# A change to a kernel

A Trainium2 kernel in Tile for eight cores. Each change is traced through the code before it is run; then its result is given, and at the end why.

## The inputs

From the reference program:

~~~python
kernel_name = 'mk_adj_resnorm_d2_adj_r2_3d3980'
~~~

The reference program's inputs, by name, type and shape, before any split over the cores:

~~~text
x: bfloat16 [64, 128, 128]
adj: bfloat16 [128, 128]
L0_gnn_W: bfloat16 [128, 384]
L1_gnn_Wg0: bfloat16 [128, 128]
L1_gnn_bg0: bfloat16 [128]
L1_gnn_Wg1: bfloat16 [128, 128]
L1_gnn_bg1: bfloat16 [128]
L1_gnn_Wih: bfloat16 [4, 512, 128]
L1_gnn_Whh: bfloat16 [4, 512, 128]
L1_gnn_bih: bfloat16 [4, 512]
L1_gnn_bhh: bfloat16 [4, 512]
~~~

## The kernel

This version passes the check below.

~~~python
import math
import concourse.bass as bass
from concourse import mybir
from concourse.libnrt import PhysicalAddress, get_dma_mask_from_physical, logical_to_physical_core_id
from concourse.masks import make_identity
BF = mybir.dt.bfloat16
F32 = mybir.dt.float32
ALU = mybir.AluOpType
ACTF = mybir.ActivationFunctionType
AX = mybir.AxisListType
ENG = mybir.EngineType
GATE = [1, 0, 3, 2]
CLOCK = (1 / 1.2, 1 / 1.95)
TICK, TICK_AT, TICK_COLS = 3413.0, 1600.0, 3060.0
LAT = {"PE": 210, "ACT": 170, "DVE": 140, "POOL": 120, "SP": 2100, "Q": 0}
NBANK = 8
SLACK = 40.0
LAYOUT = ([(0, 2), (2, 2), (4, 2), (6, 2)], [(0, 4), (4, 4)], [(0, 2), (2, 2), (4, 2), (6, 2)])
STAGGER = 2000.0
WARM = 4
PART = 2
def input_shard_spec():
    return {"x": (("core_a", "core_b", "hbm"), None, None)}
def a_ps(n):
    return n / 1.2 + 51
def a_sb(n):
    return n / 1.2 + 93
def d1(n):
    return (66 + n) / 0.96
def d2(n):
    return (66 + n / 2) / 0.96
class Op:
    def __init__(self, name, alts, fn, deps=(), banks=0, frees=(), after=0.0, tail=0.0):
        self.name, self.alts, self.fn = name, alts, fn
        self.deps = [d for d in deps if d is not None]
        self.banks, self.frees, self.after, self.tail = banks, list(frees), after, tail
        self.users, self.got, self.tiles = [], [], []
        self.cols, self.part, self.wire = 0, 1.0, 0.0
        self.act_deps = []
        for d in self.deps:
            d.users.append(self)
def arrange(ops):
    for op in reversed(ops):
        dur = min(op.alts.values()) + op.cols * CLOCK[1]
        lat = LAT[min(op.alts, key=op.alts.get)]
        op.crit = dur + op.tail + op.wire + max((u.crit + lat for u in op.users), default=0)
    for op in ops:
        op.rank = op.crit + op.bias
    free = dict.fromkeys(LAT, 0.0)
    free["ACT"] = 2300.0
    bank_free = [0.0] * NBANK
    ticks = {}
    def pe_time(op, s):
        k = int((s - TICK_AT) // TICK)
        return op.alts["PE"] + op.cols * CLOCK[ticks.get(k - 1, 0) >= TICK_COLS]
    for op in ops:
        op.nread, op.readers, op.freed = {}, {}, {}
    for op in ops:
        for owner, k in op.frees:
            owner.nread[k] = owner.nread.get(k, 0) + 1
    todo = {op: len(op.deps) for op in ops}
    ready = [op for op in ops if not op.deps]
    end = {}
    plan = []
    while ready:
        avail = sorted(t for t in bank_free if t is not None)
        best = {}
        for op in ready:
            if op.banks > len(avail):
                continue
            r0 = max(op.after, avail[op.banks - 1] if op.banks else 0.0)
            for e in op.alts:
                r = r0
                for d in op.deps:
                    t, de = end[d]
                    if not (de == e == "PE"):
                        t += LAT[de]
                    if t + op.wire > r:
                        r = t + op.wire
                best.setdefault(e, []).append((max(r, free[e]), op))
        pick = None
        for e, cands in best.items():
            t0 = min(c[0] for c in cands) + SLACK
            s, op = max((c for c in cands if c[0] <= t0), key=lambda c: c[1].rank)
            dur = pe_time(op, s) if e == "PE" else op.alts[e]
            late = 0
            if len(op.alts) > 1:
                late = int(min(max(free[x], s) + d for x, d in op.alts.items() if x != e) < s + dur)
            key = (s, late)
            if pick is None or key < pick[0]:
                pick = (key, e, s, dur, op)
        key, e, s, dur, op = pick
        free[e] = s + dur
        end[op] = (s + dur, e)
        op.dur = dur
        if e == "PE":
            k = int((s + dur / 2 - TICK_AT) // TICK)
            ticks[k] = ticks.get(k, 0) + op.cols * op.part
        if op.banks:
            op.readers, op.freed = {}, {}
            order = sorted((t, b) for b, t in enumerate(bank_free) if t is not None)[:op.banks]
            op.got = [b for _, b in order]
            for b in op.got:
                bank_free[b] = None
        for owner, k in op.frees:
            b = owner.got[k]
            owner.readers[k] = owner.readers.get(k, owner.nread[k]) - 1
            owner.freed[k] = max(owner.freed.get(k, 0.0), s + dur + LAT[e])
            if not owner.readers[k]:
                bank_free[b] = owner.freed[k]
        ready.remove(op)
        for u in op.users:
            todo[u] -= 1
            if not todo[u]:
                ready.append(u)
        plan.append((s, e, op))
    assert len(plan) == len(ops)
    plan.sort(key=lambda x: x[0])
    return plan
def kernel(tc, ins, outs):
    nc = tc.nc
    P = 128
    AB, NP = 2, 4
    SB = PART
    NS = 8 // SB
    GROUPS, EARLY, LATE = LAYOUT
    NG = len(GROUPS)
    x, adj, W = ins["x"], ins["adj"], ins["L0_gnn_W"]
    Wg0, bg0 = ins["L1_gnn_Wg0"], ins["L1_gnn_bg0"]
    Wg1, bg1 = ins["L1_gnn_Wg1"], ins["L1_gnn_bg1"]
    Wih, Whh = ins["L1_gnn_Wih"], ins["L1_gnn_Whh"]
    bih, bhh = ins["L1_gnn_bih"], ins["L1_gnn_bhh"]
    out = outs[0]
    sc = 1.0 / math.sqrt(32.0)
    AP_ = AB * P
    def flat(ap):
        return ap.rearrange("p a b -> p (a b)")
    def over_b(ap, n=AB):
        return ap.unsqueeze(1).to_broadcast([P, n, P])
    with (
        tc.sbuf_pool(name="const", bufs=1) as cp,
        tc.tile_pool(name="dr", bufs=1, space=bass.MemoryType.DRAM) as dp,
        tc.psum_pool(name="ps", bufs=1) as pp,
        tc.manual_schedule(),
    ):
        count = [0]
        def sb(shape, dt=BF, name="t"):
            count[0] += 1
            return cp.tile(shape, dt, name=f"{name}_{count[0]}")
        xt = [sb([P, AB, P], name="x") for i in range(NP)]
        adj_sb, W_sb = sb([P, P], name="adj"), sb([P, 384], name="W")
        wg0, wg1 = sb([P, P], name="wg0"), sb([P, P], name="wg1")
        b0r, b1r = sb([P, P], name="b0r"), sb([P, P], name="b1r")
        bias8 = sb([P, 4, P], name="bias8")
        xT = sb([P, 8, P], name="xT")
        wihT, whhT = sb([P, 4, 4, P], name="wihT"), sb([P, 3, 4, P], name="whhT")
        def load_t(dst, src):
            nc.sync.dma_start_transpose(dst.rearrange("p a b -> p (a b)").unsqueeze(1), src)
        for b in (0, 4):
            load_t(xT[:, b:b + 4], x[b:b + 4].rearrange("b t f -> (b t) f"))
        nc.scalar.dma_start(out=adj_sb[:], in_=adj[:, :])
        ident = sb([P, P], name="ident")
        make_identity(nc, ident[:])
        nc.gpsimd.dma_start(out=W_sb[:], in_=W[:, :])
        one = sb([P, 1], F32, name="one")
        nc.vector.memset(one[:], 1.0)
        warm_src = sb([P, 512], name="warm_src")
        nc.vector.memset(warm_src[:], 0.0)
        junk = sb([P, 1], F32, name="junk")
        nc.scalar.activation(junk[:], one[:], ACTF.Exp)
        for t in (b0r, b1r):
            nc.vector.memset(t[:], 0.0)
        nc.vector.memset(flat(bias8[:]), 0.0)
        onec = sb([P, 1], name="onec")
        nc.vector.memset(onec[:], 1.0)
        mhalf = sb([P, 4], F32, name="mhalf")
        nc.vector.memset(mhalf[:], -0.5)
        rs, rsb = sb([P, P], name="rs"), sb([P, AB, P], name="rsb")
        nc.vector.memset(rs[:], 0.0)
        nc.vector.memset(flat(rsb[:]), 0.0)
        NM = 4 * SB
        mTp = [sb([P, P], name="mTp") for s in range(NS)]
        for t in mTp:
            nc.vector.memset(t[:], 0.0)
        vaug = [sb([P, AB, 4, 33], name="vaug") for i in range(NP)]
        for v in vaug:
            nc.gpsimd.memset(v[:, :, :, 32:33], 1.0)
        msel = sb([P, NM, P], name="msel")
        nc.gpsimd.tensor_scalar(msel[:], ident[:, 0:NM].unsqueeze(2).to_broadcast([P, NM, P]), -1.0, 0.0, ALU.mult, ALU.add)
        e8 = sb([P, 4], name="e8")
        nc.vector.tensor_add(e8[:], ident[:, 0:4], ident[:, 4:8])
        eg = sb([P, 4], name="eg")
        for c in range(4):
            nc.vector.tensor_copy(eg[:, c:c + 1], e8[:, GATE[c]:GATE[c] + 1])
        for i in range(NP):
            nc.gpsimd.dma_start(out=xt[i][:], in_=x[AB * i:AB * i + AB].rearrange("b t f -> t b f"))
        load_t(wihT[:, 0:2].rearrange("p a c r -> p (a c) r"), Wih[0:2].rearrange("a r k -> (a r) k"))
        nc.sync.dma_start(out=b0r[0:1], in_=bg0[:].unsqueeze(0))
        nc.sync.dma_start(out=b1r[0:1], in_=bg1[:].unsqueeze(0))
        nc.sync.dma_start(out=bias8[0:4], in_=bih[:, :].rearrange("p (g h) -> g p h", g=4))
        nc.sync.dma_start(out=bias8[4:8], in_=bhh[:, :].rearrange("p (g h) -> g p h", g=4))
        nc.sync.dma_start(out=wg0[:], in_=Wg0[:, :])
        nc.sync.dma_start(out=wg1[:], in_=Wg1[:, :])
        load_t(whhT[:, 0:2].rearrange("p a c r -> p (a c) r"), Whh[1:3].rearrange("a r k -> (a r) k"))
        load_t(wihT[:, 2:4].rearrange("p a c r -> p (a c) r"), Wih[2:4].rearrange("a r k -> (a r) k"))
        load_t(whhT[:, 2], Whh[3])
        warm = pp.tile([P, 512], F32, name="warm", offset=7 * 2048)
        for _ in range(3):
            nc.tensor.matmul(warm[:], warm_src[:, 0:P], warm_src[:], start=True, stop=True)
        mb, adjT, mbT = sb([P, P], name="mb"), sb([P, P], name="adjT"), sb([P, P], name="mbT")
        qkT = [sb([P, 2, SB, P], name="qkT") for s in range(NS)]
        PT = [sb([P, 4, SB, P], name="PT") for s in range(NS)]
        mx = [sb([P, 4, SB], name="mx") for s in range(NS)]
        x1 = [sb([P, AB, P], name="x1") for i in range(NP)]
        x1w = [sb([P, 4, P], name="x1w") for _ in EARLY]
        hT = sb([P, 8, P], name="hT")
        ops = []
        now = [0.0]
        def op(name, alts, fn, deps=(), **kw):
            cols = alts.pop("cols", 0)
            part = alts.pop("part", 1.0)
            o = Op(name, alts, fn, deps, **kw)
            o.cols, o.part, o.bias = cols, part, now[0]
            ops.append(o)
            return o
        def pe(cols, extra=0, part=1.0):
            return {"PE": extra, "cols": cols, "part": part}
        def psum(o, k=0):
            return o.tiles[k]
        def copy(e, dst, src):
            (nc.scalar.copy if e == "ACT" else nc.vector.tensor_copy)(dst, src)
        def relu(e, dst, src):
            if e == "ACT":
                nc.scalar.activation(dst, src, ACTF.Relu)
            else:
                nc.vector.tensor_relu(dst, src)
        def both(n):
            return {"ACT": a_ps(n), "DVE": d1(n)}
        T0 = 2500.0
        XT = [3200.0, 3200.0, 4400.0, 4400.0]
        o_mb = op("mb", {"DVE": 102}, lambda e: nc.vector.tensor_scalar(mb[:], adj_sb[:], 0.0, -1e30, ALU.is_equal, ALU.mult), after=T0 + 300)
        o_adjp = op("adjp", pe(128), lambda e: nc.tensor.transpose(psum(o_adjp)[:].bitcast(BF)[:, 0:P], adj_sb[:], ident[:]), banks=1, after=T0 + 300)
        o_adjT = op("adjT", both(P), lambda e: copy(e, adjT[:], psum(o_adjp)[:].bitcast(BF)[:, 0:P]), [o_adjp], frees=[(o_adjp, 0)])
        o_mbT = op("mbT", {"DVE": 102}, lambda e: nc.vector.tensor_scalar(mbT[:], adjT[:], 0.0, -1e30, ALU.is_equal, ALU.mult), [o_adjT])
        o_rp = op("rp", pe(128), lambda e: nc.tensor.matmul(psum(o_rp)[0:1, 0:P], onec[:], adjT[:], start=True, stop=True), [o_adjT], banks=1)
        o_rs = op("rs", both(P), lambda e: copy(e, rs[0:1], psum(o_rp)[0:1, 0:P]), [o_rp], frees=[(o_rp, 0)])
        o_rsb = op("rsb", both(AP_), lambda e: copy(e, rsb[0:1], psum(o_rp)[0:1, 0:P].unsqueeze(1).to_broadcast([1, AB, P])), [o_rp], frees=[(o_rp, 0)])
        def project(i):
            s, q = divmod(i * AB, SB)
            def qk(e):
                for k in range(2):
                    nc.tensor.matmul(psum(o_qk)[:, AP_ * k:AP_ * k + AP_], W_sb[:, P * k:P * k + P], flat(xT[:, AB * i:AB * i + AB]), start=(k == 0), stop=(k == 1), skip_group_check=True)
            def vp(e):
                for b in range(AB):
                    nc.tensor.matmul(psum(o_vp)[:, P * b:P * b + P], xT[:, AB * i + b], W_sb[:, 256:384], start=(b == 0), stop=(b == AB - 1), skip_group_check=True)
            o_qk = op(f"qk{i}", pe(2 * AP_), qk, banks=1, after=XT[i])
            o_q = [op(f"qkT{i}{k}", both(AP_), lambda e, k=k: copy(e, qkT[s][:, k, q:q + AB], psum(o_qk)[:, AP_ * k:AP_ * k + AP_].rearrange("p (b t) -> p b t", b=AB)), [o_qk]) for k in range(2)]
            for o in o_q:
                o.frees = [(o_qk, 0)]
            o_vp = op(f"vp{i}", pe(AP_), vp, banks=1, after=XT[i])
            o_v = op(f"vaug{i}", both(AP_), lambda e: copy(e, vaug[i][:, :, :, 0:32], psum(o_vp)[:, 0:AP_].rearrange("p (b h d) -> p b h d", b=AB, h=4)), [o_vp], frees=[(o_vp, 0)])
            return o_q, o_v
        def scores(s, k, deps):
            def masks(e, h):
                nc.tensor.matmul(psum(o_m[h])[:, 0:SB * P], ident[:], over_b((mb if k == 0 else mbT)[:], SB), start=True, stop=False, skip_group_check=True)
            def fn(e):
                for b in range(SB):
                    for h in range(4):
                        r = slice(32 * h, 32 * h + 32)
                        nc.tensor.matmul(psum(o_m[h])[:, P * b:P * b + P], qkT[s][r, k, b], qkT[s][r, 1 - k, b], start=False, stop=(k == 0 and b == SB - 1), skip_group_check=True)
            o_m = []
            for h in range(4):
                o_m.append(op(f"M{s}{k}{h}", pe(SB * P), lambda e, h=h: masks(e, h), deps[:2], banks=1))
            return o_m, op(f"S{s}{k}", pe(SB * P, 220, 0.25), fn, o_m + deps[2:])
        def attend(s, qs, sig_after):
            o_s, o_sq = scores(s, 0, [o_mb, None] + qs)
            maxes = []
            for h in range(4):
                def mxf(e, h=h):
                    nc.vector.reduce_max(mx[s][:, h], psum(o_s[h])[:, 0:SB * P].rearrange("p (b t) -> p b t", b=SB), AX.X)
                maxes.append(op(f"max{s}{h}", {"DVE": d1(SB * P)}, mxf, [o_sq], frees=[(o_s[h], 0)]))
            o_mt = op(f"mt{s}", pe(128), lambda e: nc.tensor.transpose(psum(o_mt)[:].bitcast(BF)[0:NM, 0:P], flat(mx[s][:]), ident[:]), maxes, banks=1)
            o_m = op(f"mTp{s}", {"DVE": 131, "ACT": 158}, lambda e: copy(e, mTp[s][0:NM], psum(o_mt)[:].bitcast(BF)[0:NM, 0:P]), [o_mt], frees=[(o_mt, 0)])
            o_t, o_tq = scores(s, 1, [o_mbT, None] + qs)
            exps = []
            for h in range(4):
                def nm(e, h=h):
                    for b in range(SB):
                        nc.tensor.matmul(psum(o_t[h])[:, P * b:P * b + P], msel[:, SB * h + b], mTp[s][:], start=False, stop=(b == SB - 1), skip_group_check=True)
                o_n = op(f"nm{s}{h}", pe(SB * P), nm, [o_m, o_tq], after=6500.0)
                exps.append(op(f"exp{s}{h}", {"ACT": a_ps(SB * P)}, lambda e, h=h: nc.scalar.activation(flat(PT[s][:, h]), psum(o_t[h])[:, 0:SB * P], ACTF.Exp, scale=sc), [o_n], frees=[(o_t[h], 0)]))
            return exps
        per = SB // AB
        qv, exps = [], []
        for s in range(NS):
            now[0] = STAGGER * per * (NS - s)
            qv += [project(i) for i in range(per * s, per * s + per)]
            exps.append(attend(s, [o for q in qv[per * s:] for o in q[0]], None))
        now[0] = 0.0
        o_table = op("table", {"ACT": 1380}, lambda e: nc.scalar.activation(junk[:], one[:], ACTF.Sigmoid), [o for e in exps for o in e])
        now[0] = -1e6
        for k in range(WARM):
            o_k = op(f"warm{k}", pe(256), None, after=1600.0 + 100 * k, banks=1)
            o_k.fn = lambda e, o_k=o_k: nc.tensor.matmul(psum(o_k)[:, 0:256], warm_src[:, 0:P], warm_src[:, 0:256], start=True, stop=True)
            o_k.frees = [(o_k, 0)]
        now[0] = 0.0
        def body(i):
            now[0] = STAGGER * (NP - i)
            s, q0 = divmod(i * AB, SB)
            def pv(e):
                for b in range(AB):
                    for h in range(4):
                        o = b * 132 + h * 33
                        nc.tensor.matmul(psum(o_pv)[:, o:o + 33], PT[s][:, h, q0 + b], vaug[i][:, b, h], start=(b == 0 and h == 0), stop=(b == AB - 1 and h == 3), skip_group_check=True)
            rec = sb([P, 4 * AB], F32, name="rec")
            att, y = sb([P, AB, 4, 32], name="att"), sb([P, AB, P], name="y")
            st, mv = sb([P, AB, 6], F32, name="st"), sb([P, AB, 2], F32, name="mv")
            ve, rstd = sb([P, AB], F32, name="ve"), sb([P, AB], F32, name="rstd")
            nm_, nbi = sb([P, AB], F32, name="nm"), sb([P, AB], F32, name="nb")
            def pvv():
                return psum(o_pv)[:, 0:AB * 132].rearrange("p (c d) -> p c d", d=33)
            def bn(e):
                for b in range(AB):
                    nc.vector.bn_stats(st[:, b], y[:, b])
            def aggr(e):
                for b in range(AB):
                    nc.vector.bn_aggr(mv[:, b], st[:, b])
            def rst(e):
                nc.gpsimd.tensor_scalar_add(ve[:], mv[:, :, 1], 1e-5)
                nc.gpsimd.tensor_tensor(rstd[:], ve[:], mhalf[:, 0:AB], ALU.pow)
            def nbias(e):
                nc.gpsimd.tensor_scalar(nm_[:], mv[:, :, 0], -1.0, 0.0, ALU.mult, ALU.add)
                nc.gpsimd.tensor_tensor(nbi[:], nm_[:], rstd[:], ALU.mult)
            def apply(e):
                for b in range(AB):
                    if e == "ACT":
                        nc.scalar.activation(x1[i][:, b], y[:, b], ACTF.Identity, scale=rstd[:, b:b + 1], bias=nbi[:, b:b + 1])
                        continue
                    nc.vector.tensor_scalar(x1[i][:, b], y[:, b], mv[:, b, 0:1], rstd[:, b:b + 1], ALU.subtract, ALU.mult)
            o_pv = op(f"pv{i}", {"PE": 230}, pv, exps[s] + [qv[i][1]], banks=1)
            o_rec = op(f"rec{i}", {"DVE": 115}, lambda e: nc.vector.reciprocal(rec[:], pvv()[:, :, 32]), [o_pv])
            o_att = op(f"att{i}", {"DVE": 335}, lambda e: nc.vector.tensor_tensor(att[:].rearrange("p b h d -> p (b h) d"), pvv()[:, :, 0:32], rec[:].unsqueeze(2).to_broadcast([P, 4 * AB, 32]), ALU.mult), [o_rec], frees=[(o_pv, 0)])
            o_y = op(f"y{i}", {"DVE": 202}, lambda e: nc.vector.tensor_tensor(flat(y[:]), att[:].rearrange("p b h d -> p (b h d)"), flat(xt[i][:]), ALU.add), [o_att])
            o_bn = op(f"bn{i}", {"DVE": 404}, bn, [o_y])
            o_ag = op(f"ag{i}", {"DVE": 150}, aggr, [o_bn])
            o_r = op(f"rstd{i}", {"POOL": 950}, rst, [o_ag])
            o_nb = op(f"nb{i}", {"POOL": 450}, nbias, [o_r])
            o_x1 = op(f"x1_{i}", {"ACT": 600}, apply, [o_r, o_nb])
            o_x1.act_deps = [o_nb]
            xd = dp.tile([AB, P, P], BF, name=f"xd{i}")
            o_d = op(f"xd{i}", {"SP": 60}, lambda e: nc.sync.dma_start(out=xd[:].rearrange("b t f -> t b f"), in_=x1[i][:]), [o_x1])
            o_w = []
            for f, (b0, nb) in enumerate(EARLY):
                lo, hi = max(b0, AB * i), min(b0 + nb, AB * i + AB)
                if lo < hi:
                    def wr(e, f=f, b0=b0, lo=lo, hi=hi):
                        nc.sync.dma_start(out=x1w[f][32 * (lo - b0):32 * (hi - b0)], in_=xd[lo - AB * i:hi - AB * i].rearrange("b (k j) f -> (b k) j f", j=4))
                    o_w.append(op(f"x1w{i}{f}", {"SP": 60}, wr, [o_d]))
            def z(e):
                for b in range(AB):
                    nc.tensor.matmul(psum(o_z)[:, P * b:P * b + P], x1[i][:, b], adjT[:], start=(b == 0), stop=(b == AB - 1), skip_group_check=True)
            zT, h1, z2T = sb([P, AB, P], name="zT"), sb([P, AB, P], name="h1"), sb([P, AB, P], name="z2T")
            def u(e):
                nc.tensor.matmul(psum(o_u)[:, 0:AP_], rs[:], over_b(b0r[:]), start=True, stop=False, skip_group_check=True)
                for b in range(AB):
                    nc.tensor.matmul(psum(o_u)[:, P * b:P * b + P], zT[:, b], wg0[:], start=False, stop=(b == AB - 1), skip_group_check=True)
            def z2(e):
                for b in range(AB):
                    nc.tensor.matmul(psum(o_z2)[:, P * b:P * b + P], h1[:, b], adjT[:], start=(b == 0), stop=(b == AB - 1), skip_group_check=True)
            def u2(e):
                nc.tensor.matmul(psum(o_u2)[:, 0:AP_], b1r[:], flat(rsb[:]), start=True, stop=False)
                nc.tensor.matmul(psum(o_u2)[:, 0:AP_], wg1[:], flat(z2T[:]), start=False, stop=True)
            o_z = op(f"z{i}", pe(AP_), z, [o_x1, o_adjT], banks=1)
            o_zT = op(f"zT{i}", both(AP_), lambda e: copy(e, flat(zT[:]), psum(o_z)[:, 0:AP_]), [o_z], frees=[(o_z, 0)])
            o_u = op(f"u{i}", pe(2 * AP_), u, [o_zT, o_rs], banks=1)
            o_h1 = op(f"h1_{i}", both(AP_), lambda e: relu(e, flat(h1[:]), psum(o_u)[:, 0:AP_]), [o_u], frees=[(o_u, 0)])
            o_z2 = op(f"z2_{i}", pe(AP_), z2, [o_h1], banks=1)
            o_z2T = op(f"z2T{i}", both(AP_), lambda e: copy(e, flat(z2T[:]), psum(o_z2)[:, 0:AP_]), [o_z2], frees=[(o_z2, 0)])
            o_u2 = op(f"u2_{i}", pe(2 * AP_), u2, [o_z2T, o_rsb], banks=1)
            o_hT = op(f"hT{i}", both(AP_), lambda e: relu(e, flat(hT[:, AB * i:AB * i + AB]), psum(o_u2)[:, 0:AP_]), [o_u2], frees=[(o_u2, 0)])
            return o_hT, o_w
        bodies = [body(i) for i in range(NP)]
        def cell(g, p, s, xs, shape, hout, h, gc, state, last_write, limit):
            n = math.prod(shape)
            first = h is None
            use = [1, 2, 3] if first else [0, 1, 2, 3]
            per = min(4, 512 // n)
            parts = [use[i:i + per] for i in range(0, len(use), per)]
            nk = len(use)
            def view(t):
                return t.rearrange("p (b n) -> p b n", b=shape[0]) if len(shape) == 2 else t
            def xpart(e):
                for j, gs in enumerate(parts):
                    ps = psum(o_xp, j)
                    k = len(gs)
                    nc.tensor.matmul(ps[:, 0:k * n].rearrange("p (a n) -> p a n", n=n), bias8[:, p], eg[:, gs[0]:gs[0] + k].unsqueeze(2).to_broadcast([P, k, n]), start=True, stop=False, skip_group_check=True)
                    for a, c in enumerate(gs):
                        nc.tensor.matmul(view(ps[:, a * n:a * n + n]), wihT[:, p, GATE[c]], xs, start=False, stop=(first and a == k - 1), skip_group_check=True)
            def hpart(e):
                for j, gs in enumerate(parts):
                    for a, c in enumerate(gs):
                        nc.tensor.matmul(psum(o_xp, j)[:, a * n:a * n + n], whhT[:, p - 1, GATE[c]], h[1][:], start=False, stop=(a == len(gs) - 1), skip_group_check=True)
            o_xp = op(f"X{g}{p}{s}", pe(2 * nk * n), xpart, [limit] + last_write, banks=len(parts))
            dep = o_xp
            if not first:
                dep = op(f"H{g}{p}{s}", pe(nk * n), hpart, [o_xp, h[0]])
            if first:
                gc = sb([P, 2, n], name="gc")
            sg = sb([P, 3, n], name="sg")
            acts = []
            for j, gs in enumerate(parts):
                sig = [c for c in gs if c < 3]
                if sig:
                    o_a = op(f"sg{g}{p}{s}{j}", {"ACT": a_ps(len(sig) * n)}, lambda e, j=j, sig=sig: nc.scalar.activation(flat(sg[:, sig[0]:sig[-1] + 1]), psum(o_xp, j)[:, 0:len(sig) * n], ACTF.Sigmoid), [dep, o_table], frees=[(o_xp, j)])
                    acts.append(o_a)
                if 3 in gs:
                    q = (len(gs) - 1) * n
                    o_a = op(f"tg{g}{p}{s}", {"ACT": a_ps(n)}, lambda e, j=j, q=q: nc.scalar.activation(gc[:, 1], psum(o_xp, j)[:, q:q + n], ACTF.Tanh), [dep, o_table], frees=[(o_xp, j)])
                    acts.append(o_a)
            o_tg = acts[-1]
            gn = sb([P, 2, n], name="gc")
            if first:
                o_c = op(f"c{g}{p}{s}", {"DVE": d2(n)}, lambda e: nc.vector.tensor_tensor(gn[:, 0], sg[:, 1], gc[:, 1], ALU.mult), acts)
            else:
                pr = sb([P, 2, n], name="pr")
                o_pr = op(f"pr{g}{p}{s}", {"DVE": d2(2 * n)}, lambda e: nc.vector.tensor_tensor(flat(pr[:]), flat(sg[:, 0:2]), flat(gc[:]), ALU.mult), acts + [state])
                o_c = op(f"c{g}{p}{s}", {"DVE": d2(n)}, lambda e: nc.vector.tensor_tensor(gn[:, 0], pr[:, 0], pr[:, 1], ALU.add), [o_pr])
            th = sb([P, n], name="th")
            o_th = op(f"th{g}{p}{s}", {"ACT": a_sb(n)}, lambda e: nc.scalar.activation(th[:], gn[:, 0], ACTF.Tanh), [o_c])
            if hout is None:
                hn = sb([P, n], name="hn")
                o_h = op(f"h{g}{p}{s}", {"DVE": d2(n)}, lambda e: nc.vector.tensor_tensor(hn[:], sg[:, 2], th[:], ALU.mult), [o_th])
            else:
                hn = None
                o_h = op(f"h{g}{p}{s}", {"DVE": d1(n)}, lambda e: nc.vector.tensor_tensor(hout, view(sg[:, 2]), view(th[:]), ALU.mult), [o_th])
            return (o_h, hn), gn, o_c, o_tg
        def lstm(g):
            b0, nb = GROUPS[g]
            now[0] = STAGGER * (NP - b0 / AB)
            hv = hT[:, b0:b0 + nb]
            write = [bodies[i][0] for i in range(NP) if AB * i < b0 + nb and b0 < AB * i + AB]
            done = []
            sigs = [None, None]
            for p in range(4):
                w = p + 1
                nw = P // w
                if P % w == 0:
                    fl = hv.rearrange("p b (k j) -> p (b k) j", j=w)
                    cols = [fl[:, :, j] for j in range(w)]
                    shape = [nb * nw]
                else:
                    v = hv[:, :, 0:nw * w].rearrange("p b (k j) -> p b k j", j=w)
                    cols = [v[:, :, :, j] for j in range(w)]
                    shape = [nb, nw]
                h, gc, state = None, None, None
                for s in range(w):
                    h, gc, state, sig = cell(g, p, s, cols[s], shape, cols[s] if s == w - 1 else None, h, gc, state, write, sigs[-2])
                    sigs.append(sig)
                write = [h[0]]
                done.append(h[0])
            return done
        lstms = [lstm(g) for g in range(NG)]
        begun = [False]
        sends = []
        def gather(k, ev, dst):
            sem = cc.sems[k]
            for arm in tc.SwitchCoreId([ENG.Pool, ENG.SP], n=256):
                def phys(rank):
                    return logical_to_physical_core_id(arm.logical - arm.logical % 8 + rank, arm.node_id_4, trn_type="TRN2")
                me, root = arm.logical % 8, phys(0)
                if me:
                    to = PhysicalAddress.from_phys(root)
                    cc.remote_dma(ev[:, me], ev[:, 0], remote_sem=sem, pid=to.pnc, routing_id=to.rid,
                                  dma_engine_mask=get_dma_mask_from_physical(arm.pa.phys, root))
                else:
                    cc.wait_entry_barrier(synchronizes=[ev[:, 1:8]])
                    n = sum(get_dma_mask_from_physical(phys(r), root).bit_count() for r in range(1, 8))
                    cc.wait_inc(sem, n, acquire=[ev[:, 1:8]])
                    nc.sync.dma_start(out=dst, in_=ev[:])
        def finish(b0, nb, j0, nj, layer):
            now[0] = 0.0
            f = [i for i, (a, n) in enumerate(EARLY) if a <= b0 < a + n][0]
            q, rows, kk = 32 * (b0 - EARLY[f][0]), 32 * nb, 32 * EARLY[f][1]
            deps = [lstms[g][layer] for g, (a, n) in enumerate(GROUPS) if a < b0 + nb and b0 < a + n]
            deps += [w for i in range(NP) if AB * i < EARLY[f][0] + EARLY[f][1] and EARLY[f][0] < AB * i + AB for w in bodies[i][1]]
            fl = hT[:, b0:b0 + nb].rearrange("p b (k j) -> p (b k) j", j=4)
            def yp(e):
                ps = psum(o_yp)
                nc.tensor.matmul(ps[0:rows, 0:nj * P], ident[0:kk, q:q + rows], flat(x1w[f][0:kk, j0:j0 + nj]), start=True, stop=False, skip_group_check=True)
                for j in range(nj):
                    nc.tensor.matmul(ps[0:rows, P * j:P * j + P], fl[:, :, j0 + j], ident[:], start=False, stop=(j == nj - 1), skip_group_check=True)
            st, mv = sb([rows, nj, 6], F32, name="st2"), sb([rows, nj, 2], F32, name="mv2")
            ve, rstd = sb([rows, nj], F32, name="ve2"), sb([rows, nj], F32, name="rstd2")
            nm_, nbi = sb([rows, nj], F32, name="nm2"), sb([rows, nj], F32, name="nb2")
            ev = sb([rows, 8, nj * P], name="every")
            k = len(sends)
            sends.append(ev)
            def ag(e):
                for j in range(nj):
                    nc.vector.bn_aggr(mv[:, j], st[:, j])
            def rst(e):
                nc.gpsimd.tensor_scalar_add(ve[:], mv[:, :, 1], 1e-5)
                nc.gpsimd.tensor_tensor(rstd[:], ve[:], mhalf[0:rows, 0:nj], ALU.pow)
            def nbias(e):
                nc.gpsimd.tensor_scalar(nm_[:], mv[:, :, 0], -1.0, 0.0, ALU.mult, ALU.add)
                nc.gpsimd.tensor_tensor(nbi[:], nm_[:], rstd[:], ALU.mult)
            def apply(e, j):
                src = psum(o_yp)[0:rows, P * j:P * j + P]
                if e == "ACT":
                    nc.scalar.activation(ev[:, 0, P * j:P * j + P], src, ACTF.Identity, scale=rstd[:, j:j + 1], bias=nbi[:, j:j + 1])
                else:
                    nc.vector.tensor_scalar(ev[:, 0, P * j:P * j + P], src, mv[:, j, 0:1], rstd[:, j:j + 1], ALU.subtract, ALU.mult)
            o_yp = op(f"yp{b0}{nj}", pe(2 * nj * P, 200 if rows < P else 0), yp, deps, banks=1)
            bns = [op(f"bn2{b0}{nj}{j}", {"DVE": 198}, lambda e, j=j: nc.vector.bn_stats(st[:, j], psum(o_yp)[0:rows, P * j:P * j + P]), [o_yp]) for j in range(nj)]
            o_ag = op(f"ag2{b0}{nj}", {"DVE": 75 * nj}, ag, bns)
            o_r = op(f"rstd2{b0}{nj}", {"POOL": 600 + 200 * nj}, rst, [o_ag])
            o_nb = op(f"nbf{b0}{nj}", {"POOL": 450}, nbias, [o_r])
            aps = [op(f"o{b0}{nj}{j}", {"ACT": 251}, lambda e, j=j: apply(e, j), [o_r, o_nb], frees=[(o_yp, 0)]) for j in range(nj)]
            for o in aps:
                o.act_deps = [o_nb]
            dst = out[:, :, :].rearrange("(r b) (k j) f -> b k r j f", r=8, j=4)[b0:b0 + nb, :, :, j0:j0 + nj].rearrange("b k r j f -> (b k) r (j f)")
            o_s = op(f"send{b0}{nj}", {"POOL": 100}, lambda e: gather(k, ev, dst), aps)
            o_st = op(f"store{b0}{nj}", {"Q": {3: 2185, 1: 1456}[nj] * rows / P + 350}, lambda e: None, [o_s], tail=1100.0)
            o_st.wire = 2500.0
        for b0, nb in EARLY:
            finish(b0, nb, 0, 3, 2)
        for b0, nb in LATE:
            finish(b0, nb, 3, 1, 3)
        plan = arrange(ops)
        def emit(part):
            for start, e, o in part:
                o.tiles = [pp.tile([P, 512], F32, name=f"{o.name}_{j}", offset=2048 * b) for j, b in enumerate(o.got)]
                o.fn(e)
        cut = [o.name for _, _, o in plan].index("table")
        emit(plan[:cut])
        with tc.collective(replica_groups=[list(range(8))], shared_outs=[e[:] for e in sends], sems=len(sends)) as cc:
            emit(plan[cut:])
~~~

## The check

Each version is built for the chip and then run in the instruction-level simulator with its race detector on. The run must end, and the outputs must be finite and agree with the reference within bounds. A version can fail by a data race, a semaphore race, a deadlock, NaN or inf, wrong values, a read of memory that it has not written, or a refusal by the build. The simulator fills memory that was never written with NaN and refuses most reads of bytes that still belong to an earlier tile. Tile gives a tile its slot at its first write; tiles of one tag take their slots in the order in which the code first writes them, while other ready work may be reordered; a deadlock over slots is found when the kernel is built. The race detector takes semaphore waits and drains, with what follows from them, as order. Queue order serves between TensorE's matmuls and transposes, except in the row-tile case below; on another engine it does not order a compute instruction's write after an earlier compute instruction's read, whatever the distance. It also counts as data races, when nothing orders them, two engines on one PSUM bank and 32-partition quadrant, reads included; two matmuls from different row tiles of one tiling mode into one bank and quadrant; and two Pool instructions in which different Q7 cores both read or both write the same 16 partitions, the cores being counted from each operand's start partition. A wait on an engine's compute instruction covers its earlier compute instructions. Most reads of SBUF or PSUM bytes last written under another tensor's name are refused, padding included.

## Change 1, to the kernel above

~~~diff
--- before.py
+++ after.py
@@ -15,7 +15,9 @@
 LAT = {"PE": 210, "ACT": 170, "DVE": 140, "POOL": 120, "SP": 2100, "Q": 0}
 NBANK = 8
 SLACK = 40.0
-LAYOUT = ([(0, 2), (2, 2), (4, 2), (6, 2)], [(0, 4), (4, 4)], [(0, 2), (2, 2), (4, 2), (6, 2)])
+TWOS = [(0, 2), (2, 2), (4, 2), (6, 2)]
+MIX = [(0, 4), (4, 2), (6, 2)]
+LAYOUT = ([TWOS] * 4, [(0, 4), (4, 4)], MIX)
 STAGGER = 2000.0
 WARM = 4
 PART = 2
@@ -124,7 +126,6 @@
     SB = PART
     NS = 8 // SB
     GROUPS, EARLY, LATE = LAYOUT
-    NG = len(GROUPS)
     x, adj, W = ins["x"], ins["adj"], ins["L0_gnn_W"]
     Wg0, bg0 = ins["L1_gnn_Wg0"], ins["L1_gnn_bg0"]
     Wg1, bg1 = ins["L1_gnn_Wg1"], ins["L1_gnn_bg1"]
@@ -178,15 +179,15 @@
         rs, rsb = sb([P, P], name="rs"), sb([P, AB, P], name="rsb")
         nc.vector.memset(rs[:], 0.0)
         nc.vector.memset(flat(rsb[:]), 0.0)
-        NM = 4 * SB
         mTp = [sb([P, P], name="mTp") for s in range(NS)]
-        for t in mTp:
-            nc.vector.memset(t[:], 0.0)
+        mx = sb([P, NS, 4, 32], name="mx")
+        nc.vector.memset(mx[:].rearrange("p s h c -> p (s h c)"), 0.0)
         vaug = [sb([P, AB, 4, 33], name="vaug") for i in range(NP)]
         for v in vaug:
             nc.gpsimd.memset(v[:, :, :, 32:33], 1.0)
-        msel = sb([P, NM, P], name="msel")
-        nc.gpsimd.tensor_scalar(msel[:], ident[:, 0:NM].unsqueeze(2).to_broadcast([P, NM, P]), -1.0, 0.0, ALU.mult, ALU.add)
+        e32, msel = sb([P, SB], name="e32"), sb([P, SB, P], name="msel")
+        nc.vector.tensor_reduce(e32[:], ident[:].rearrange("p (h c) -> p c h", h=4)[:, 0:SB], AX.X, ALU.add)
+        nc.gpsimd.tensor_scalar(msel[:], e32[:].unsqueeze(2).to_broadcast([P, SB, P]), -1.0, 0.0, ALU.mult, ALU.add)
         e8 = sb([P, 4], name="e8")
         nc.vector.tensor_add(e8[:], ident[:, 0:4], ident[:, 4:8])
         eg = sb([P, 4], name="eg")
@@ -210,7 +211,6 @@
         mb, adjT, mbT = sb([P, P], name="mb"), sb([P, P], name="adjT"), sb([P, P], name="mbT")
         qkT = [sb([P, 2, SB, P], name="qkT") for s in range(NS)]
         PT = [sb([P, 4, SB, P], name="PT") for s in range(NS)]
-        mx = [sb([P, 4, SB], name="mx") for s in range(NS)]
         x1 = [sb([P, AB, P], name="x1") for i in range(NP)]
         x1w = [sb([P, 4, P], name="x1w") for _ in EARLY]
         hT = sb([P, 8, P], name="hT")
@@ -271,23 +271,25 @@
             o_m = []
             for h in range(4):
                 o_m.append(op(f"M{s}{k}{h}", pe(SB * P), lambda e, h=h: masks(e, h), deps[:2], banks=1))
-            return o_m, op(f"S{s}{k}", pe(SB * P, 220, 0.25), fn, o_m + deps[2:])
+            return o_m, op(f"S{s}{k}", pe(SB * P, 0, 0.25), fn, o_m + deps[2:])
         def attend(s, qs, sig_after):
             o_s, o_sq = scores(s, 0, [o_mb, None] + qs)
             maxes = []
             for h in range(4):
                 def mxf(e, h=h):
-                    nc.vector.reduce_max(mx[s][:, h], psum(o_s[h])[:, 0:SB * P].rearrange("p (b t) -> p b t", b=SB), AX.X)
+                    nc.vector.reduce_max(mx[:, s, h, 0:SB], psum(o_s[h])[:, 0:SB * P].rearrange("p (b t) -> p b t", b=SB), AX.X)
                 maxes.append(op(f"max{s}{h}", {"DVE": d1(SB * P)}, mxf, [o_sq], frees=[(o_s[h], 0)]))
-            o_mt = op(f"mt{s}", pe(128), lambda e: nc.tensor.transpose(psum(o_mt)[:].bitcast(BF)[0:NM, 0:P], flat(mx[s][:]), ident[:]), maxes, banks=1)
-            o_m = op(f"mTp{s}", {"DVE": 131, "ACT": 158}, lambda e: copy(e, mTp[s][0:NM], psum(o_mt)[:].bitcast(BF)[0:NM, 0:P]), [o_mt], frees=[(o_mt, 0)])
+            o_mt = op(f"mt{s}", pe(128), lambda e: nc.tensor.transpose(psum(o_mt)[:].bitcast(BF)[:, 0:P], flat(mx[:, s]), ident[:]), maxes, banks=1)
+            o_m = op(f"mTp{s}", {"DVE": 131, "ACT": 158}, lambda e: copy(e, mTp[s][:], psum(o_mt)[:].bitcast(BF)[:, 0:P]), [o_mt], frees=[(o_mt, 0)])
             o_t, o_tq = scores(s, 1, [o_mbT, None] + qs)
             exps = []
+            def nm(e):
+                for b in range(SB):
+                    for h in range(4):
+                        r = slice(32 * h, 32 * h + 32)
+                        nc.tensor.matmul(psum(o_t[h])[:, P * b:P * b + P], msel[r, b], mTp[s][r], start=False, stop=(b == SB - 1), skip_group_check=True)
+            o_n = op(f"nm{s}", pe(SB * P, 0, 0.25), nm, [o_m, o_tq], after=3500.0)
             for h in range(4):
-                def nm(e, h=h):
-                    for b in range(SB):
-                        nc.tensor.matmul(psum(o_t[h])[:, P * b:P * b + P], msel[:, SB * h + b], mTp[s][:], start=False, stop=(b == SB - 1), skip_group_check=True)
-                o_n = op(f"nm{s}{h}", pe(SB * P), nm, [o_m, o_tq], after=6500.0)
                 exps.append(op(f"exp{s}{h}", {"ACT": a_ps(SB * P)}, lambda e, h=h: nc.scalar.activation(flat(PT[s][:, h]), psum(o_t[h])[:, 0:SB * P], ACTF.Exp, scale=sc), [o_n], frees=[(o_t[h], 0)]))
             return exps
         per = SB // AB
@@ -336,16 +338,16 @@
                     if e == "ACT":
                         nc.scalar.activation(x1[i][:, b], y[:, b], ACTF.Identity, scale=rstd[:, b:b + 1], bias=nbi[:, b:b + 1])
                         continue
-                    nc.vector.tensor_scalar(x1[i][:, b], y[:, b], mv[:, b, 0:1], rstd[:, b:b + 1], ALU.subtract, ALU.mult)
+                    (nc.vector if e == "DVE" else nc.gpsimd).tensor_scalar(x1[i][:, b], y[:, b], mv[:, b, 0:1], rstd[:, b:b + 1], ALU.subtract, ALU.mult)
             o_pv = op(f"pv{i}", {"PE": 230}, pv, exps[s] + [qv[i][1]], banks=1)
             o_rec = op(f"rec{i}", {"DVE": 115}, lambda e: nc.vector.reciprocal(rec[:], pvv()[:, :, 32]), [o_pv])
             o_att = op(f"att{i}", {"DVE": 335}, lambda e: nc.vector.tensor_tensor(att[:].rearrange("p b h d -> p (b h) d"), pvv()[:, :, 0:32], rec[:].unsqueeze(2).to_broadcast([P, 4 * AB, 32]), ALU.mult), [o_rec], frees=[(o_pv, 0)])
-            o_y = op(f"y{i}", {"DVE": 202}, lambda e: nc.vector.tensor_tensor(flat(y[:]), att[:].rearrange("p b h d -> p (b h d)"), flat(xt[i][:]), ALU.add), [o_att])
+            o_y = op(f"y{i}", {"DVE": 202, "POOL": 625}, lambda e: (nc.vector if e == "DVE" else nc.gpsimd).tensor_tensor(flat(y[:]), att[:].rearrange("p b h d -> p (b h d)"), flat(xt[i][:]), ALU.add), [o_att])
             o_bn = op(f"bn{i}", {"DVE": 404}, bn, [o_y])
             o_ag = op(f"ag{i}", {"DVE": 150}, aggr, [o_bn])
             o_r = op(f"rstd{i}", {"POOL": 950}, rst, [o_ag])
             o_nb = op(f"nb{i}", {"POOL": 450}, nbias, [o_r])
-            o_x1 = op(f"x1_{i}", {"ACT": 600}, apply, [o_r, o_nb])
+            o_x1 = op(f"x1_{i}", {"DVE": 446, "ACT": 774, "POOL": 1530}, apply, [o_r])
             o_x1.act_deps = [o_nb]
             xd = dp.tile([AB, P, P], BF, name=f"xd{i}")
             o_d = op(f"xd{i}", {"SP": 60}, lambda e: nc.sync.dma_start(out=xd[:].rearrange("b t f -> t b f"), in_=x1[i][:]), [o_x1])
@@ -434,16 +436,17 @@
                 hn = None
                 o_h = op(f"h{g}{p}{s}", {"DVE": d1(n)}, lambda e: nc.vector.tensor_tensor(hout, view(sg[:, 2]), view(th[:]), ALU.mult), [o_th])
             return (o_h, hn), gn, o_c, o_tg
-        def lstm(g):
-            b0, nb = GROUPS[g]
-            now[0] = STAGGER * (NP - b0 / AB)
-            hv = hT[:, b0:b0 + nb]
-            write = [bodies[i][0] for i in range(NP) if AB * i < b0 + nb and b0 < AB * i + AB]
-            done = []
-            sigs = [None, None]
-            for p in range(4):
-                w = p + 1
-                nw = P // w
+        write = [[bodies[b // AB][0]] for b in range(8)]
+        last = []
+        def layer(p):
+            w = p + 1
+            nw = P // w
+            made = [None] * 8
+            for b0, nb in GROUPS[p]:
+                now[0] = STAGGER * (NP - b0 / AB)
+                hv = hT[:, b0:b0 + nb]
+                deps = [o for b in range(b0, b0 + nb) for o in write[b]]
+                deps = list(dict.fromkeys(deps))
                 if P % w == 0:
                     fl = hv.rearrange("p b (k j) -> p (b k) j", j=w)
                     cols = [fl[:, :, j] for j in range(w)]
@@ -453,13 +456,17 @@
                     cols = [v[:, :, :, j] for j in range(w)]
                     shape = [nb, nw]
                 h, gc, state = None, None, None
+                sigs = [None, None]
                 for s in range(w):
-                    h, gc, state, sig = cell(g, p, s, cols[s], shape, cols[s] if s == w - 1 else None, h, gc, state, write, sigs[-2])
+                    h, gc, state, sig = cell(b0, p, s, cols[s], shape, cols[s] if s == w - 1 else None, h, gc, state, deps, sigs[-2])
                     sigs.append(sig)
-                write = [h[0]]
-                done.append(h[0])
-            return done
-        lstms = [lstm(g) for g in range(NG)]
+                for b in range(b0, b0 + nb):
+                    made[b] = h[0]
+            for b in range(8):
+                write[b] = [made[b]]
+            last.append(made)
+        for p in range(4):
+            layer(p)
         begun = [False]
         sends = []
         def gather(k, ev, dst):
@@ -481,7 +488,7 @@
             now[0] = 0.0
             f = [i for i, (a, n) in enumerate(EARLY) if a <= b0 < a + n][0]
             q, rows, kk = 32 * (b0 - EARLY[f][0]), 32 * nb, 32 * EARLY[f][1]
-            deps = [lstms[g][layer] for g, (a, n) in enumerate(GROUPS) if a < b0 + nb and b0 < a + n]
+            deps = list(dict.fromkeys(last[layer][b0:b0 + nb]))
             deps += [w for i in range(NP) if AB * i < EARLY[f][0] + EARLY[f][1] and EARLY[f][0] < AB * i + AB for w in bodies[i][1]]
             fl = hT[:, b0:b0 + nb].rearrange("p b (k j) -> p (b k) j", j=4)
             def yp(e):
@@ -515,13 +522,13 @@
             o_ag = op(f"ag2{b0}{nj}", {"DVE": 75 * nj}, ag, bns)
             o_r = op(f"rstd2{b0}{nj}", {"POOL": 600 + 200 * nj}, rst, [o_ag])
             o_nb = op(f"nbf{b0}{nj}", {"POOL": 450}, nbias, [o_r])
-            aps = [op(f"o{b0}{nj}{j}", {"ACT": 251}, lambda e, j=j: apply(e, j), [o_r, o_nb], frees=[(o_yp, 0)]) for j in range(nj)]
+            aps = [op(f"o{b0}{nj}{j}", {"DVE": 319, "ACT": 344}, lambda e, j=j: apply(e, j), [o_r], frees=[(o_yp, 0)]) for j in range(nj)]
             for o in aps:
                 o.act_deps = [o_nb]
             dst = out[:, :, :].rearrange("(r b) (k j) f -> b k r j f", r=8, j=4)[b0:b0 + nb, :, :, j0:j0 + nj].rearrange("b k r j f -> (b k) r (j f)")
             o_s = op(f"send{b0}{nj}", {"POOL": 100}, lambda e: gather(k, ev, dst), aps)
-            o_st = op(f"store{b0}{nj}", {"Q": {3: 2185, 1: 1456}[nj] * rows / P + 350}, lambda e: None, [o_s], tail=1100.0)
-            o_st.wire = 2500.0
+            o_st = op(f"store{b0}{nj}", {"Q": max({3: 2185, 1: 1456}[nj] * rows / P, 1100.0)}, lambda e: None, [o_s], tail=1450.0)
+            o_st.wire = 3200.0
         for b0, nb in EARLY:
             finish(b0, nb, 0, 3, 2)
         for b0, nb in LATE:
~~~

### Trace

1. The hunks, in order.
- `LAYOUT`: `GROUPS` becomes four copies of `TWOS`, one per layer; `LATE` becomes `MIX`; `NG` goes.
- `mx` becomes one zeroed `[P, NS, 4, 32]` tile. The `mTp` memsets go. `msel` shrinks to `[P, SB, P]`, built from a new `e32` made by `tensor_reduce` with add.
- `scores`: the extra cost of 220 becomes 0.
- `attend`: the maximum goes to `mx[:, s, h, 0:SB]`, the transpose becomes 128x128, and the four `nm` ops become one row-tiled op.
- `y` may run on POOL. `x1_` may run on DVE, ACT or POOL, and its dependency on `o_nb` goes.
- The LSTM is built layer by layer, with `write` and `last` kept per batch.
- `finish`: dependencies come from `last`; `aps` may run on DVE or ACT and lose `o_nb`; the store estimates change.

2. LSTM layers. For p=0 and (b0,nb)=(0,2), `write[0]` and `write[1]` both hold `bodies[0][0]`, and `dict.fromkeys` leaves one op. For p=2, w=3 and nw=42, the shape is `[2, 42]` and n=84. For p=3, w=4 and nw=32, the shape is `[64]`. `made` covers batches 0 to 7 because `TWOS` does. For n=256 (p=0) `per` is 2, so `use=[1,2,3]` needs 2 banks, inside 8. These indices close.

3. `MIX` in `finish`. (0,4): f=0, q=0, rows=128, kk=128. (4,2): f=1, q=0, rows=64. (6,2): f=1, q=64, rows=64. `ident[0:kk, q:q+rows]` stays within 128 columns. `last[3][4:6]` holds one op. `sends` has 2+3=5 entries, and `sems=len(sends)` follows. This closes.

4. The new `mx`. Does the transpose read unwritten columns? The memset covers all 4*4*32 columns per partition, and the maxima overwrite columns 0 and 1 of each 32. `flat(mx[:, s])` is `[P,128]`, so the transpose fills 128 partitions and `mTp[s][:]` is written whole. Removing its memset leaves no unwritten row.

5. `msel`. `ident` viewed as `p (h c) -> p c h`, cut to c<2, is `[P,2,4]`. The sum over h gives `e32[p,c]=1` where p%32==c. After the multiply by -1, `msel[32h+b, b, :]` is -1. Row slice r of `mTp` holds the maximum of (h,b) at row 32h+b, so K=32 selects it. The arithmetic is right.

6. Row tiles. Do two row tiles meet in a bank? Head h always uses r=32h and writes `o_t[h]`, a bank of its own; `S` uses the same tile for the same head. Both b trips write disjoint columns of the masks' already started group, with `start=False`. The mask matmul uses the full array and comes earlier on TensorE, whose matmuls the Trainium skill's TensorE page says start and complete in program order. The single `o_n` precedes each `exp`. This closes.

7. The reduction as an instruction. `nc.vector.tensor_reduce(e32[:], ident[:].rearrange("p (h c) -> p c h", h=4)[:, 0:SB], AX.X, ALU.add)` writes `e32`, made by `sb([P, SB], name="e32")` with default `dt=BF`. It is therefore an add reduction accumulating four terms into a bfloat16 output. The passing code's `reduce_max` with a bfloat16 output sums nothing, and its `bn_stats` goes into F32. `e8` is an elementwise add. The values 0 and 1 are exact, so the number is harmless; but the builder's check of low-precision accumulation would look at op and dtype, not at values. No line opens an allowance around it. The Trainium skill does not say how that check is drawn. This stands as the first suspect, at trace time, before any schedule.

8. POOL work. `att`, `xt`, `y`, `mv`, `rstd` and `x1` are SBUF tiles, so GpSimd may touch them. `x1_` on DVE or POOL reads `mv` and `rstd`, both complete after `o_r`. This is legal.

9. The dropped `o_nb`. On ACT, `apply` reads `bias=nbi[:, b:b + 1]`, written by `nbias` in `o_nb`. Does anything keep `o_nb` ahead? `o_x1.act_deps = [o_nb]` is set, but `arrange` reads only `op.deps`, both in `todo` and in `for d in op.deps`. `act_deps` has no reader. Order therefore depends on the plan.

10. Case x1. After `o_r` ends at t, both `o_nb` and `x1_` are ready at t+120. POOL's candidate is the higher rank, and `x1_` has the long `crit` while `o_nb` has no users, so its `crit` is 450. If DVE is free, DVE takes `x1_` (446 is shortest, late=0). If DVE is busy and ACT is free, ACT takes it at t+120 and `o_nb` is planned no earlier; the stable sort then emits the read of `nbi` before its only write. If both are busy, POOL takes `x1_`. The failure is possible per body, not certain.

11. Case aps. Three j become ready with `o_nb` at one time s. DVE takes j=0 (319). ACT takes j=1 with late=0, since DVE would end at s+638 against s+344. `o_nb` has key (s,0) and was created before `aps`, so it comes first in `ready` and POOL tends to come first in `best`; then the write precedes the read, and Tile places the wait from program order. An earlier ready ACT op changes the dictionary order, and an earlier ready POOL op can delay `o_nb`. So this too depends on the plan.

12. Banks. `o_n` joins four ops and takes no bank, and `exp` still frees `o_t[h]`. The mask ops still take one bank each, after `mb` or `mbT`; `qk` ranks above them. No new hold appears.

13. Weighing. The bfloat16 add reduction of step 7 is met at build on every schedule if the check covers it. The unordered `nbi` read of steps 9 to 11 comes later and depends on engine choice; it would be a read of unwritten memory. The rest closes. The forecast is a refusal at the `e32` reduction, with the `nbi` read second.

Verdict before the run: the build refuses it (chance of passing: 30 in 100).

### Result

The version was refused by the build.

~~~text
ValueError: Not accumulating in float32! This might be a precision bug. Fix or silence `with nc.allow_low_precision(reason=...):`
~~~

## Trying a fix

Step 7 found this: the message rejects the ALU.add reduction because e32 takes sb's default BF. The repair supplies an F32 output; msel stays BF. Step 9's separate fault is mended too: arrange must honour act_deps whenever ACT is the chosen engine, leaving DVE and POOL free.

~~~diff
--- before.py
+++ after.py
@@ -73,6 +73,9 @@
             r0 = max(op.after, avail[op.banks - 1] if op.banks else 0.0)
             for e in op.alts:
+                need = op.act_deps if e == "ACT" else []
+                if any(d not in end for d in need):
+                    continue
                 r = r0
-                for d in op.deps:
+                for d in op.deps + need:
                     t, de = end[d]
                     if not (de == e == "PE"):
@@ -186,5 +189,5 @@
         for v in vaug:
             nc.gpsimd.memset(v[:, :, :, 32:33], 1.0)
-        e32, msel = sb([P, SB], name="e32"), sb([P, SB, P], name="msel")
+        e32, msel = sb([P, SB], F32, name="e32"), sb([P, SB, P], name="msel")
         nc.vector.tensor_reduce(e32[:], ident[:].rearrange("p (h c) -> p c h", h=4)[:, 0:SB], AX.X, ALU.add)
         nc.gpsimd.tensor_scalar(msel[:], e32[:].unsqueeze(2).to_broadcast([P, SB, P]), -1.0, 0.0, ALU.mult, ALU.add)
~~~

With e32 in F32 the sum is accumulated as the message asks, and the 0 and -1 values remain exact in msel. ACT can now start apply only after o_nb ends plus its latency, so the sorted plan writes nbi first. e32 holds 4 more bytes of data per partition. The changed plan, the row-tiled nm and the new POOL alternatives have not run yet; a fault hidden there is the main risk, but the trace closes those paths. Chance of passing: 72 in 100.

The patched version passed the check.

The run confirms that an F32 `e32` satisfies the build and that the patched version, which was not run on a chip, meets the check. This cures the refusal. The `arrange` hunk orders a real read of `nbi` and gives up only ACT starts of `apply` before `o_nb` has ended and its planned latency has passed. Its need is not proven. "The trace closes those paths" was an argument; the run, not the trace, settles them for the emitted plan.

## Why change 1 failed

The build judges an accumulating instruction by its operation and output dtype, not by the values it will hold. The rule comes from the builder and is raised while the kernel is traced. Before the change, `msel` came straight from `ident` through `tensor_scalar`, and the bfloat16 reductions were `reduce_max`, which add nothing.

On a chip. The build refuses this version, so no program exists and nothing reaches a chip.

The trace in hindsight. Step 7 decided it. That the builder's check would fire on operation and dtype was there an informed expectation; the message bears it out.

Step 10 is false in one case: "ACT takes it at t+120". If DVE frees before t+448 (t+120+774-446), ACT's key is (t+120, 1), equal to POOL's, and the engine first in `best` wins. `o_nb` precedes `x1_` in `ready`, so that can be POOL, which then takes `x1_`.

Step 12's "`qk` ranks above them" holds within one stage; across stages it was not shown.

The gap of step 9 was real in the code: `act_deps` had no reader. The build refused the failing version before its own plan could run, and the patched version plans with that dependency. Steps 3 to 6 are consistent with the pass.

To carry over. When a change adds a `tensor_reduce` with `ALU.add`, check the dtype of its output tile, including a helper's default such as `dt=BF`, even where the sums are exact. An F32 output meets the check; the message also offers `nc.allow_low_precision(reason=...)` where the narrow output is meant.
